# A change to a kernel

A Trainium2 kernel in raw Bass. Each change is traced through the code before it is run; then its result is given, and at the end why.

## The inputs

From the reference program:

~~~python
kernel_name = 'mk_xattn_seq_d2_seqx_r2_98df86'
~~~

The reference program's inputs, by name, type and shape:

~~~text
x: float32 [16, 256, 512]
ctx_1024: float32 [16, 256, 512]
mask_BxSxS2_bk0: bool [16, 256, 256]
L0_xattn_qn_w: float32 [512]
L0_xattn_qn_b: float32 [512]
L0_xattn_cn_w: float32 [512]
L0_xattn_cn_b: float32 [512]
L0_xattn_n2_w: float32 [512]
L0_xattn_n2_b: float32 [512]
L0_xattn_q_w: float32 [512, 512]
L0_xattn_kv_w: float32 [512, 1024]
L0_xattn_proj_w: float32 [512, 512]
L0_xattn_proj_b: float32 [512]
L0_xattn_fc1_w: float32 [512, 2048]
L0_xattn_fc1_b: float32 [2048]
L0_xattn_fc2_w: float32 [2048, 512]
L0_xattn_fc2_b: float32 [512]
L1_xattn_Wq1: float32 [16, 512, 32]
L1_xattn_Wk1: float32 [16, 512, 32]
L1_xattn_Wv1: float32 [16, 512, 32]
L1_xattn_Wq2: float32 [16, 512, 32]
L1_xattn_Wk2: float32 [16, 512, 32]
L1_xattn_Wv2: float32 [16, 512, 32]
L1_xattn_ln1_g: float32 [512]
L1_xattn_ln1_b: float32 [512]
L1_xattn_ln2_g: float32 [512]
L1_xattn_ln2_b: float32 [512]
L1_xattn_ln3_g: float32 [512]
L1_xattn_ln3_b: float32 [512]
L1_xattn_fc1_w: float32 [512, 512]
L1_xattn_fc1_b: float32 [512]
L1_xattn_fc2_w: float32 [512, 512]
L1_xattn_fc2_b: float32 [512]
~~~

## The kernel

This version passes the check below. Parts that the changes do not touch are left out, as marked.

~~~python
import math
from contextlib import ExitStack
import numpy as np
import concourse.bass as bass
from concourse import mybir
F32 = mybir.dt.float32
F32R = mybir.dt.float32r
BF16 = mybir.dt.bfloat16
I32 = mybir.dt.int32
U8 = mybir.dt.uint8
ALU = mybir.AluOpType
ACT = mybir.ActivationFunctionType
AX_X = mybir.AxisListType.X
P = 128
B, S, C = 16, 256, 512
H = 16
DH = C // H
KC = C // P
HC = P // DH
# ... lines 20 to 26 left out
UNITS = KC * TT * 2
# ... lines 28 to 59 left out
class Signals(dict):
# ... lines 61 to 66 left out
    def clear(self):
        self.nc.clear_and_free_semaphores(list(self.values()))
BASE = 16512
KB = 1024
SLOT = 16 * KB
# ... lines 72 to 74 left out
class Room:
    def __init__(self, nc, kind, start, size):
        self.nc, self.kind, self.at, self.end = nc, kind, start, start + size
        assert self.end <= ROOM_END
    def __call__(self, name, shape, dt=F32):
        t = self.nc.alloc_sbuf_tensor_at(f"{self.kind}_{name}", shape, dt, offset=BASE + self.at)
        self.at += (math.prod(shape[1:]) * SIZE[dt] + 31) // 32 * 32
        assert self.at <= self.end, (self.kind, name)
# ... lines 83 to 114 left out
def attention_phase(nc, kind, x_src, ctx_src, mask_src, dst, mats, vecs, common, last):
    masked_ctx, causal, cross = kind == "mask", kind == "causal", kind == "cross"
    lengths = not masked_ctx
# ... lines 118 to 127 left out
    def squares(b):
        return (causal and not (isinstance(b, int) and b == 0)
                or masked_ctx and not (isinstance(b, int) and b == 0)
                or cross and not (isinstance(b, int) and b <= 1))
# ... lines 132 to 138 left out
    if masked_ctx:
# ... lines 140 to 149 left out
        prob = r("prob", [P, 4, TT, S])
        V = r("v", [P, TT, H, DH])
        z32 = r("z32", [P, KC, S])
        probT = room(5 * SLOT, SLOT)("probT", [P, 8, 512])
# ... lines 154 to 173 left out
        raw = [probT[:, 0:4, :], probT[:, 4:8, :], prob[:].rearrange("p u t s -> p u (t s)"), stage[:]]
    else:
        xT = [rest(f"xT_{part}", [P, KC, S], F32R) for part in ("hi", "lo")]
        probT = rest("probT", [P, 8, 512])
        prob = rest("prob", [P, 4, TT, S])
# ... lines 179 to 207 left out
    if causal:
# ... lines 209 to 213 left out
        raw = [room(REST + at * KB, 8 * KB)(f"raw{i}", [P, KC, C])[:] for i, at in enumerate((44, 52, 36))]
# ... lines 215 to 240 left out
    where = dict(zip(
        {"mask": ("SC0", "SC1", "SC2", "SC3", "PT", "O", "W0", "W1"),
         "causal": ("SC0", "SC1", "W1", "O", "SC2", "SC3", "W0", "PT"),
         "cross": ("SC0", "SC1", "W0", "O", "SC2", "SC3", "W1", "PT")}[kind],
        banks(nc, kind, {
            "mask": ("scores0", "scores1", "scores2", "scores3", "probsT", "attended", "work0", "work1"),
            "causal": ("scores0", "scores1", "work1", "attended", "scores2", "scores3", "work0", "probsT"),
            "cross": ("scores0", "scores1", "work0", "attended", "scores2", "scores3", "work1", "probsT")}[kind])))
    SC = [where[f"SC{i}"] for i in range(HC)]
    PT, O, W0, W1 = where["PT"], where["O"], where["W0"], where["W1"]
    HALF = C // 2
    T_BANK = (W1, O) if causal else (SC[2], SC[3], SC[2], SC[3])
    def t_bank(b, k):
        if cross and isinstance(b, int) and b == 0:
            return W1 if k == 1 else W0
        if cross and k >= 2:
            return W1 if k == 3 else W0
        return T_BANK[k]
    def turned_rows(b, k):
        if squares(b):
            return t32[k // 2][:, k % 2] if masked_ctx else t32[k][:]
        return t_bank(b, k)[:].rearrange("p (c t) -> p c t", c=2)
    def project_bank(b, t):
        return SC[2 + t] if isinstance(b, int) and b == B else W1
# ... lines 265 to 271 stand in the diff
    def where_vecs():
        if masked_ctx:
            return [(wraw[:, i, :], v) for i, v in enumerate(vecs[0:4])]
        out = [(g_rep[:], vecs[0].partition_broadcast(P)), (b_rep[:], vecs[1].partition_broadcast(P))]
        if cross:
            out += [(f1b[:], vecs[2]), (f2b[:], vecs[3].partition_broadcast(P)),
                    (g3[:], vecs[4].partition_broadcast(P)), (b3[:], vecs[5].partition_broadcast(P))]
        return out
    NV = len(where_vecs()) + (2 if cross else 0)
    WIDTH = (P, S) if causal else (S, S)
    FROM = (0, P) if causal else (0, S)
    def sync(sp):
        def load_rows(b, first=False):
            if not first:
                if masked_ctx and (not isinstance(b, int) or b > 1):
                    hold(sp, s["rows_stored"], 2 * IT * (b - 1), s)
                else:
                    hold(sp, s["t_ps"], NP * b, s)
                if cross:
                    hold(sp, s["x_seen"], b, s)
# ... lines 292 to 299 left out
        def rows_by_quads(b):
            if not isinstance(b, int) or b > 2:
                hold(sp, s["t_ps"], NP * (b - 1) + 2, s)
            for t in range(TT):
                at = x_src[bass.ds(b, 1), t * P:(t + 1) * P]
                for q in range(QUADS):
                    sp.dma_start(x_quads[t][q * QUAD:(q + 1) * QUAD],
                                 at[:, :, q * P:(q + 1) * P].rearrange("o (a j) c -> j (o a) c", j=QUAD)
                                 ).then_inc(s["x_quads_loaded"], IT)
        def rows_to_see(b):
            hold(sp, s["x_seen"], b, s)
            if isinstance(b, int) and b <= 2:
# ... lines 312 to 397 left out
        def turn(b, prev=True, nxt=True, after=True, late=True):
# ... lines 399 to 424 left out
            elif after:
                load_rows(b + 2)
            if not cross and isinstance(b, int) and b == B:
# ... lines 428 to 434 left out
        yield from turn(0, prev=False, late=False)
# ... lines 436 to 443 left out
        yield from turn(B, nxt=False, after=False)
# ... lines 445 to 450 left out
    def gpsimd(pool):
# ... lines 452 to 488 left out
        def gain(b, k):
            hold(pool, s["t_ps"], NP * b + k + 1, s)
            at = 2 * (k // 2)
            for i in range(2):
                ch = 2 * (k % 2) + i
                ins = pool.tensor_scalar(t32[k // 2][:, k % 2, i, :], t32[k // 2][:, k % 2, i, :],
                                         wcol[:, at, ch:ch + 1], wcol[:, at + 1, ch:ch + 1], ALU.mult, ALU.add)
            ins.then_inc(s["t_act"], 1)
        def turned_hi(b, k):
            if k % 2 == 0 and not (isinstance(b, int) and b == 0):
# ... lines 499 to 518 left out
        def query0(b, c):
            n = KC * b + c + 1
            if c > 0 or not isinstance(b, int) or b > 0:
# ... lines 522 to 561 left out
        def turn(b, prev=True, cur=True, nxt=True):
            if masked_ctx:
                if nxt:
                    normalise(b + 1)
                elif cur:
# ... lines 567 to 665 left out
        yield from turn(0, prev=False)
# ... lines 667 to 670 left out
        if lengths:
# ... lines 672 to 674 left out
        yield from turn(B, cur=False, nxt=False)
# ... lines 676 to 678 left out
    def scalar(act):
        def matrix_hi(i, quarters=range(KC)):
            act.wait_ge(s[f"stage_loaded{i}"], IT)
            for k in quarters:
                act.activation(W[i][:, 0, k], raw[i][:, k], ACT.Copy, scale=-SCALE if i == 0 else 1.0
                               ).then_inc(s["w_hi_done"], 1)
        def turned(b, k):
            act.wait_ge(s["t_ps"], NP * b + k + 1)
            if masked_ctx:
                at = 2 * (k // 2)
                for i in range(2):
                    ch = 2 * (k % 2) + i
                    ins = act.activation(t32[k // 2][:, k % 2, i, :], turned_rows(b, k)[:, i], ACT.Identity,
                                         scale=wcol[:, at, ch:ch + 1], bias=wcol[:, at + 1, ch:ch + 1])
                ins.then_inc(s["t_act"], 1)
                return
            if causal and k == 1 and (not isinstance(b, int) or b > 0):
                act.wait_ge(s["v_ps"], 2 * b)
            to = (xT if k < 2 else cT)[0][:, 2 * (k % 2):2 * (k % 2) + 2, :]
            act.activation(to, turned_rows(b, k), ACT.Copy).then_inc(s["t_hi"], 1)
        def qk(b, c):
            n = KC * b + c + 1
            act.wait_ge(s["qk_ps"], n)
            if c >= 2 or not isinstance(b, int) or b > 0:
                act.wait_ge(s["s_ready"], n - 2)
            elif cross:
                act.wait_ge(last["s_ready"], KC * B + c - 1)
            G = QK_BANK
            act.activation(QK[:, c % 2, 1:3, :], G[:].rearrange("p (a s) -> p a s", a=2), ACT.Copy
                           ).then_inc(s["qk_hi"], 1)
        def values(b, h):
            act.wait_ge(s["v_ps"], 2 * b + h + 1)
            if not isinstance(b, int) or b > 0:
                act.wait_ge(s["av_done"], KC * b - (0 if h else 2))
            act.activation(V[:, :, h * H // 2:(h + 1) * H // 2, :],
                           V_BANK[:].rearrange("p (t h d) -> p t h d", t=TT, d=DH), ACT.Copy
                           ).then_inc(s["v_ready"], 1)
        def exps(b, u):
            act.wait_ge(s["masked"], UNITS * b + u + 1)
            c, h = u // HC, u % HC
            for qt in range(TT):
                w = WIDTH[qt]
                ins = act.activation(prob[:, u % 4, qt, 0:w], SC[h][:, FROM[qt]:FROM[qt] + w], ACT.Exp,
                                     bias=low[:, u % 4, qt:qt + 1], scale=-1.0,
                                     accum_out=sums[:, c // 2, qt, HC * (c % 2) + h:HC * (c % 2) + h + 1])
            ins.then_inc(s["exp_done"], 1)
        def copy(b, u):
            c = u // HC
            act.wait_ge(s["pt_ready"], UNITS * b + u + 1)
# ... lines 728 to 734 stand in the diff
        def attended(b, c, n=1):
            act.wait_ge(s["av_done"], KC * b + c + n)
            act.wait_ge(s["nan_done"], KC * b + c + n)
            for i in range(n):
                at = S * ((c + i) % 2)
                act.activation(OT[(c + i) % 2][:], O[:, at:at + S], ACT.Identity,
                               bias=nan0[:, (c + i) % KC:(c + i) % KC + 1]).then_inc(s["ot_done"], 1)
        def post_hi(b, p):
            if cross:
                act.wait_ge(s["post_ps"], 2 * (b - 1) + p + 1)
                for i in range(2):
                    ch = 2 * p + i
                    ins = act.activation(x2T[0][:, ch, :], POST_BANK[p][:, i * S:(i + 1) * S], ACT.Identity,
                                         scale=gb_col[:, 0, ch:ch + 1])
            else:
                act.wait_ge(s["z_done"], KC * (b - 1) + 2 * p + 3)
                if p == 0 and (not isinstance(b, int) or b > 1):
                    act.wait_ge(s["proj_ps"], TT * (b - 1))
                ins = act.activation(zT[0][:, 2 * p:2 * p + 2, :], z32[:, 2 * p:2 * p + 2, :], ACT.Copy)
            ins.then_inc(s["post_hi"], 1)
        def last_relu(b):
            for m in range(KC):
                act.wait_ge(s["f1_ps"], 2 * (b - 1) + m + 1)
                act.activation(h32[:, m, :], END_BANK[m][:, 0:S], ACT.Relu, bias=f1c[:, m:m + 1]
                               ).then_inc(s["f1_act"], 1)
        def relu(b, p):
            act.wait_ge(s["f1_ps"], 2 * (b - 1) + p + 1)
            act.wait_ge(s["bias_done"], 1)
            for i in range(2):
                m = 2 * p + i
                ins = act.activation(h32[:, m, :], (W0 if p else W1)[:, i * S:(i + 1) * S], ACT.Relu,
                                     bias=f1c[:, m:m + 1])
# ... lines 767 to 777 stand in the diff
                copy(b, 0)
                copy(b, 1)
                copy(b, 2)
            if prev:
                post_hi(b, 1)
            if not cur:
                yield ROOM
                yield ROOM
                return
            copy(b, 3)
            if prev:
                values(b, 1)
            if not nxt:
                yield ROOM
            for u in (4, 5, 6):
                exps(b, u)
            exps(b, 7)
            qk(b, 2)
            copy(b, 4)
            copy(b, 5)
# ... lines 798 to 802 left out
            if not prev:
                values(b, 1)
            if not nxt:
                yield ROOM
            for u in (8, 9, 10):
                exps(b, u)
            pair_kept(b, 0)
            exps(b, 11)
            qk(b, 3)
# ... lines 812 to 817 left out
            for u in (12, 13, 14):
                exps(b, u)
            exps(b, 15)
            if not prev:
                matrix_hi(3)
            if nxt:
                qk(b + 1, 0)
# ... lines 825 to 831 left out
            if nxt:
                values(b + 1, 0)
            else:
                yield ROOM
        def causal_turn(b, prev, cur, nxt):
# ... lines 837 to 839 left out
            if cur and prev:
                values(b, 0)
            if not cur:
                yield ROOM
            if cur:
                for u in (0, 1, 2):
                    exps(b, u)
            if cur and prev:
                attended(b, -2, 2)
            elif prev:
                attended(b, -1)
            if cur:
                exps(b, 3)
# ... lines 853 to 855 left out
                qk(b, 2)
# ... lines 857 to 862 left out
                for u in (4, 5, 6):
                    exps(b, u)
                exps(b, 7)
                if not nxt:
                    values(b, 1)
# ... lines 868 to 872 left out
                qk(b, 3)
# ... lines 874 to 878 left out
            elif cur:
                yield ROOM
            if cur:
# ... lines 882 to 889 left out
                exps(b, 8)
                if not nxt:
                    yield ROOM
                exps(b, 9)
                if nxt:
                    values(b, 1)
                exps(b, 10)
                attended(b, 0, 2)
                exps(b, 11)
# ... lines 899 to 905 left out
            if nxt:
                qk(b + 1, 0)
            if cur:
# ... lines 909 to 913 left out
                exps(b, 12)
                exps(b, 13)
                exps(b, 14)
                if not nxt:
                    attended(b, 2)
                exps(b, 15)
# ... lines 920 to 923 left out
            if cur and nxt:
                copy(b, 14)
                qk(b + 1, 1)
            elif cur:
# ... lines 928 to 930 left out
            copy(b, -1)
            attended(b, -1)
            post_hi(b, 0)
            post_hi(b, 1)
            last_relu(b)
        def cross_turn(b, prev, cur, nxt):
            if prev:
                copy(b, -1)
            if cur and prev:
                for u in (0, 1, 2):
                    exps(b, u)
            if prev:
                attended(b, -2, 2)
            if cur:
                exps(b, 3)
                qk(b, 2)
                copy(b, 0)
                copy(b, 1)
                copy(b, 2)
                values(b, 0)
# ... lines 951 to 964 stand in the diff
                values(b, 1)
            if prev:
                post_hi(b, 0)
                post_hi(b, 1)
            if cur:
                exps(b, 8)
                if nxt and not prev:
                    turned(b + 1, 2)
                exps(b, 9)
                if nxt and not prev:
                    turned(b + 1, 3)
                exps(b, 10)
                exps(b, 11)
                if prev:
                    values(b, 1)
                copy(b, 8)
            if prev:
                relu(b, 0)
            if cur:
# ... lines 984 to 993 left out
            if cur:
                if not prev:
                    copy(b, 11)
                exps(b, 12)
                exps(b, 13)
                exps(b, 14)
                if not nxt:
                    attended(b, 2)
                if nxt and not prev:
                    qk(b + 1, 0)
                exps(b, 15)
            if nxt and prev:
                qk(b + 1, 0)
# ... lines 1007 to 1011 left out
            if nxt:
                qk(b + 1, 1)
# ... lines 1014 to 1018 left out
        if masked_ctx:
# ... lines 1020 to 1032 left out
            qk(0, 0)
            exps(0, 0)
            values(0, 0)
            for u in (1, 2, 3):
                exps(0, u)
            qk(0, 1)
            yield OPENED
        if causal:
# ... lines 1041 to 1049 left out
            qk(0, 0)
            values(0, 0)
            qk(0, 1)
            yield OPENED
        if cross:
# ... lines 1055 to 1061 left out
            qk(0, 0)
            yield OPENING
            qk(0, 1)
            yield OPENING
            for u in (0, 1, 2):
                exps(0, u)
# ... lines 1068 to 1082 left out
    def vector(dve):
# ... lines 1084 to 1092 left out
        def turn_over(b, k):
# ... lines 1094 to 1101 left out
            if cross:
# ... lines 1103 to 1105 left out
                if isinstance(b, int) and b == 2:
# ... lines 1107 to 1120 left out
            if isinstance(b, int) and b == 0:
                dve.wait_ge(last["t_act"], KC * MLP_TURNS)
            elif not isinstance(b, int) or b > 1:
# ... lines 1124 to 1127 left out
        def front(b):
            dve.wait_ge(s["x_loaded"], IT * (b + 1))
            if masked_ctx and isinstance(b, int) and b == 0:
# ... lines 1131 to 1144 left out
            elif masked_ctx:
# ... lines 1146 to 1179 left out
        def cuts(b, c):
# ... lines 1181 to 1183 left out
            dve.tensor_scalar(cut[:, c % 2, :], PT[:, 0:S], 0.0, None, ALU.not_equal, ALU.add,
                              accum_out=lens[:, one]).then_inc(s["len_ready"], 1)
            dve.wait_ge(s["len_ready"], n)
# ... lines 1187 to 1191 left out
        def mask_floats(b):
            dve.wait_ge(s["m_loaded"], IT * (b + 1))
            if not isinstance(b, int) or b > 0:
                dve.wait_ge(s["masked"], UNITS * b)
# ... lines 1196 to 1199 left out
        def masks_and_minima(b, u):
# ... lines 1201 to 1205 left out
            if cross:
                dve.wait_ge(s["s_ready"], KC * b + c + 1)
                ins = dve.tensor_reduce(low[:, u % 4, :], SC[h][:].rearrange("p (t k) -> p t k", t=TT), AX_X,
                                        ALU.min)
            else:
                for qt in range(TT):
                    at = slice(FROM[qt], FROM[qt] + WIDTH[qt])
                    extra = tri[:, at] if causal else mask[:, qt, :]
                    ins = dve.tensor_tensor_reduce(SC[h][:, at], SC[h][:, at], extra, 1.0, F32_MAX, ALU.add,
                                                   ALU.min, low[:, u % 4, qt:qt + 1])
            ins.then_inc(s["masked"], 1)
        def over_sums(b, p):
            dve.wait_ge(s["exp_done"], UNITS * b + 2 * HC * (p + 1))
# ... lines 1219 to 1221 left out
        def normed(b, p):
            dve.wait_ge(s["z_ps"], 2 * b + p + 1)
            at = 2 * (p % 2)
            dve.tensor_tensor(z32[:, at:at + 2, :], OT[:].rearrange("p (c s) -> p c s", c=2),
                              O[:].rearrange("p (c s) -> p c s", c=2), ALU.mult).then_inc(s["z_done"], 2)
        def attended(b, c, n=1):
            dve.wait_ge(s["z_ps"], KC * b + c + n)
            c = c % KC
            some, at = slice(HC * (c % 2), HC * (c % 2 + n)), S * (c % 2)
            own = rs[:, :, some]
            chain.done(dve.reciprocal(own, sums[:, c // 2, :, some]))
            chain.wait()
            chain.done(dve.tensor_tensor(own, own, m_cur[:].unsqueeze(2).to_broadcast([P, TT, HC * n]), ALU.mult))
            chain.wait()
            dve.tensor_tensor(z[:, :, c * P:(c + n) * P].rearrange("p t (h d) -> p t h d", h=HC * n),
                              O[:, at:at + n * S].rearrange("p (t h d) -> p t h d", t=TT, h=HC * n),
                              own.unsqueeze(3).to_broadcast([P, TT, HC * n, DH]), ALU.mult).then_inc(s["z_done"], n)
# ... lines 1239 to 1245 left out
        def normed_rows(b, res=res):
            dve.wait_ge(s["lnrstd"], 2 * (b - 1) + 1)
            for t in range(TT):
                ins = dve.tensor_scalar(res[:, t], res[:, t], minus_mean[0][:, t:t + 1], rstd[0][:, t:t + 1],
                                        ALU.add, ALU.mult)
            ins.then_inc(s["res_done"], 1)
# ... lines 1252 to 1324 left out
        def mask_turn(b, prev, cur, nxt, after=True):
# ... lines 1326 to 1354 left out
            elif nxt:
# ... lines 1356 to 1360 left out
            elif nxt:
# ... lines 1362 to 1368 left out
            elif nxt:
# ... lines 1370 to 1392 left out
            elif nxt:
# ... lines 1394 to 1396 left out
        def causal_turn(b, prev, cur, nxt):
# ... lines 1398 to 1409 left out
            elif not cur:
# ... lines 1411 to 1413 left out
            elif prev:
# ... lines 1415 to 1480 left out
        def cross_turn(b, prev, cur, nxt, after):
            if cur and prev:
                minima(b, 0)
            if nxt and prev:
                front(b + 1)
            if cur and prev:
                cuts(b, 1)
                qk_lo(b, 2)
            if prev:
                attended(b, -2, 2)
            if cur and prev:
                rows_kept(b)
            if nxt and prev:
                rows_seen(b + 1)
            if prev:
                add_z(b)
            if cur and prev:
                minima(b, 1)
            if prev:
                row_stats()
# ... lines 1501 to 1512 stand in the diff
                turned(b + 1, 0)
            if prev:
                post_lo(b, 0)
                post_lo(b, 1)
            if cur:
                minima(b, 2, (2, 3))
            if nxt and prev:
                turned(b + 1, 1)
            if prev:
                chain.done(dve.tensor_copy(m0[:], keep[:, bass.ds((b - 1) * TT, TT)]))
                chain.wait()
            if nxt and not prev:
                turned(b + 1, 2)
                turned(b + 1, 3)
            if cur:
                cuts(b, 3)
            if not prev:
                shift_parts()
            if nxt and prev:
# ... lines 1532 to 1574 left out
        def last_sums():
            dve.wait_ge(s["exp_done"], UNITS * B)
            own = rs[:, :, HC:]
            chain.done(dve.reciprocal(own, sums[:, 1, :, HC:]))
            chain.wait()
            chain.done(dve.tensor_tensor(own, own, m_cur[:].unsqueeze(2).to_broadcast([P, TT, HC]), ALU.mult))
# ... lines 1581 to 1594 left out
        def cross_end(b):
# ... lines 1596 to 1631 left out
            for t in range(TT):
                dve.wait_ge(s["proj_ps"], TT * (b - 1) + t + 1)
                chain.done(dve.scalar_tensor_tensor(out=c_in[:, t], in0=SC[t][:], scalar=m0[:, t:t + 1],
# ... lines 1635 to 1648 left out
        def turn(b, prev=True, cur=True, nxt=True, after=True):
# ... lines 1650 to 1653 left out
            elif cross:
# ... lines 1655 to 1659 left out
        if masked_ctx:
            front(0)
            dve.wait_ge(s["columns_ps"], 1)
            dve.tensor_copy(wcol[:].rearrange("p v k -> p k v"),
                            PT[:, 0:4 * KC].rearrange("p (k v) -> p k v", k=KC)).then_inc(s["columns_ready"], 1)
# ... lines 1665 to 1734 left out
        yield from turn(0, prev=False)
# ... lines 1736 to 1745 left out
        yield from turn(B, cur=False, nxt=False)
        if cross:
            dve.sem_inc(common.s["past_cross"], 1)
    def tensor(pe):
        def turn_over(b, k):
            src = x_in if k < 2 else c_in
            if k % 2 == 0:
                if masked_ctx and k == 0 and isinstance(b, int) and b == 0:
                    pe.wait_ge(s["first_ready"], TT)
                elif masked_ctx:
                    pe.wait_ge(s["x_ready"], 4 * b + k + 2)
                elif k == 0:
# ... lines 1758 to 1767 left out
        def values(b, h, half, part=None):
            t = half
            ins = product(pe, V_BANK[:, t * HALF:(t + 1) * HALF],
                          lambda k, a: cT[a][:, k, t * P:(t + 1) * P],
                          lambda k, c: W[2][:, c, k, h * HALF:(h + 1) * HALF], part)
            if half and part != 0:
                ins.then_inc(s["v_ps"], 1)
# ... lines 1775 to 1777 left out
        def keys(b, c, half=None):
            ins = product(pe, QK_BANK[:, S:2 * S], lambda k, a: W[1][:, a, k, c * P:(c + 1) * P],
                          lambda k, p: cT[p][:, k, :], half)
            if half != 0:
                ins.then_inc(s["qk_ps"], 1)
        def energies0(b, c):
            n = KC * b + c + 1
            pe.wait_ge(s["e0_in"], n)
            if c > 0:
                turned_free(b, c - 1)
            elif not isinstance(b, int) or b > 0:
                turned_free(b - 1, KC - 1)
            if c == 1 and isinstance(b, int) and b == 0:
                pe.wait_ge(s["len_ready"], 1)
            for n, (a, p) in enumerate(PASSES):
                ins = pe.matmul(PT[:, 0:S], Q0[:, a, :], QK[:, c % 2, 2 + p, :], start=(n == 0), stop=(n == 2))
            ins.then_inc(s["e0_ps"], 1)
        def scores(b, c):
            n = KC * b + c + 1
            r = c % 2
            pe.wait_ge(s["qk_lo"], n)
            if lengths:
# ... lines 1800 to 1806 stand in the diff
                    for h in range(HC):
                        own = slice(h * DH, (h + 1) * DH)
                        ins = pe.matmul(SC[h][:, at], QK[own, r, 1 - a, qt * P:(qt + 1) * P],
                                        QK[own, r, 2 + p, 0:WIDTH[qt]], start=(m == 0),
                                        stop=(masked_ctx and m == 2))
                if lengths:
                    for h in range(HC):
                        own = slice(h * DH, (h + 1) * DH)
                        ins = pe.matmul(SC[h][:, at], ones[own, :], cut[own, r, 0:WIDTH[qt]],
                                        start=False, stop=True)
            ins.then_inc(s["s_ready"], 1)
        def turn_probs(b, u):
# ... lines 1819 to 1834 stand in the diff
        def attend(b, c, n=1):
            pe.wait_ge(s["z_done"], KC * b + c + 1)
            for c in range(c, c + n):
                pe.wait_ge(s["copied"], UNITS * b + HC * (c + 1))
                if c % 2 == 0:
                    pe.wait_ge(s["v_ready"], 2 * b + 1 + c // 2)
                at = S * (c % 2)
                for kt in range(TT):
                    q0 = P if causal and kt else 0
                    for h in range(HC):
                        ins = pe.matmul(O[h * DH:(h + 1) * DH, at + q0:at + S], V[:, kt, HC * (c % KC) + h, :],
                                        probT[:, (HC * c + h) % 8, kt * S:kt * S + S - q0],
                                        start=(kt == 0), stop=(kt == 1))
                ins.then_inc(s["av_done"], 1)
        def attended(b, c, n=1):
            pe.wait_ge(s["ot_done"], KC * b + c + n)
            for i in range(n):
                for qt in range(TT):
                    at = S * (c % 2) + (n * qt + i) * P
                    ins = pe.transpose(O[:, at:at + P], OT[(c + i) % 2][:, qt * P:(qt + 1) * P], ident[:])
            ins.then_inc(s["z_ps"], n)
        def turn_sums(b, p):
            pe.wait_ge(s["rs_done"], 2 * b + p + 1)
            pe.wait_ge(s["ot_done"], 2 * b + p + 1)
            for i in range(2):
                for qt in range(TT):
                    ins = pe.transpose(O[:, i * S + qt * P:i * S + (qt + 1) * P],
                                       rs32[:, qt, HC * i:HC * (i + 1)].rearrange("p h d -> p (h d)"), ident[:])
# ... lines 1863 to 1891 left out
        def cross_end(b):
# ... lines 1893 to 1912 left out
            for t in range(TT):
                for k in range(KC):
                    if t == 0:
                        pe.wait_ge(s["f1_lo"], 2 * (b - 1) + k + 1)
                    for n, (a, p) in enumerate(PASSES):
                        ins = pe.matmul(SC[t][:], hT[a][:, k, t * P:(t + 1) * P], W[4][:, p, k, :],
# ... lines 1919 to 1935 left out
        def scores_taken(b, u):
            pe.wait_ge(s["exp_done"], UNITS * b + u + 1)
        def mask_end(b):
            attend(b, -2, 2)
            yield ROOM
            pe.wait_ge(s["post_lo"], 2 * b - 1)
            project(b, 0, 0)
            turn_sums(b, -1)
            project(b, 1, 0)
            pe.wait_ge(s["post_lo"], 2 * b)
            project(b, 0, 1)
            project(b, 1, 1)
        def mask_turn(b, prev, cur, nxt):
            if prev:
                scores(b, 0)
                attend(b, -2, 2)
                pe.wait_ge(s["qk_lo"], KC * b + 1)
                queries(b, 1)
                keys(b, 1)
            turn_probs(b, 0)
# ... lines 1956 to 1962 stand in the diff
            if prev:
                values(b, 1, 1)
            turn_probs(b, 3)
            scores(b, 1)
            pe.wait_ge(s["qk_lo"], KC * b + 2)
            queries(b, 2)
            keys(b, 2)
            turn_probs(b, 4)
            turn_probs(b, 5)
            if prev:
# ... lines 1973 to 1979 stand in the diff
                yield ROOM
            if prev:
                project(b, 0, 1)
            else:
                values(b, 1, 1)
            turn_probs(b, 7)
            if not nxt:
                yield ROOM
            scores(b, 2)
            attend(b, 0, 2)
            pe.wait_ge(s["qk_lo"], KC * b + 3)
            queries(b, 3).then_inc(s["x_left"], 1)
            keys(b, 3)
# ... lines 1993 to 1999 stand in the diff
                yield ROOM
            if prev:
                pe.wait_ge(s["proj_read"], TT * (b - 1) + 2)
                project(b, 1, 0)
                project(b, 1, 1)
            turn_probs(b, 11)
            if not nxt:
                yield ROOM
            scores(b, 3)
            if nxt and prev:
                pe.wait_ge(s["qk_lo"], KC * (b + 1))
                pe.wait_ge(s["t_lo"], NP * (b + 1) + 2)
                queries(b + 1, 0)
                pe.wait_ge(s["t_lo"], NP * (b + 2))
                keys(b + 1, 0)
            elif nxt:
                pe.wait_ge(s["qk_lo"], KC * (b + 1))
                pe.wait_ge(s["t_lo"], NP * (b + 1) + 2)
                queries(b + 1, 0)
            turn_probs(b, 12)
            turn_probs(b, 13)
            if nxt and not prev:
                pe.wait_ge(s["t_lo"], NP * (b + 2))
                keys(b + 1, 0)
            if nxt:
                if prev:
                    pe.wait_ge(s["proj_read"], TT * b + 1)
# ... lines 2027 to 2033 stand in the diff
            else:
                yield ROOM
            turn_probs(b, 15)
        def causal_turn(b, prev, cur, nxt):
            if prev:
                turn_probs(b, -1)
            if cur:
                scores(b, 0)
            else:
                yield ROOM
            if cur and prev:
                attend(b, -2, 2)
            if not cur:
                attend(b, -1)
                yield ROOM
                yield ROOM
                attended(b, -1)
                return
            pe.wait_ge(s["qk_lo"], KC * b + 2)
            queries(b, 2)
            turn_probs(b, 0)
            energies0(b, 1)
            keys(b, 2, 0)
            turn_probs(b, 1)
# ... lines 2058 to 2064 stand in the diff
            turn_probs(b, 3)
            scores(b, 1)
            if not nxt:
# ... lines 2068 to 2083 stand in the diff
            else:
                yield ROOM
            turn_probs(b, 7)
            if not nxt:
                yield ROOM
            scores(b, 2)
            attend(b, 0, 2)
            if nxt:
                pe.wait_ge(s["t_lo"], NP * (b + 1) + 1)
                pe.wait_ge(s["qk_lo"], KC * (b + 1))
                queries(b + 1, 0, 0)
            energies0(b, 3)
            if nxt:
                pe.wait_ge(s["t_lo"], NP * (b + 2))
                queries(b + 1, 0, 1)
            else:
                yield ROOM
                yield ROOM
            turn_probs(b, 8)
            if nxt:
# ... lines 2104 to 2110 stand in the diff
            else:
                yield ROOM
            turn_probs(b, 11)
            scores(b, 3)
            if not nxt:
                attend(b, 2)
            if nxt:
                pe.wait_ge(s["qk_lo"], KC * (b + 1) + 1)
                queries(b + 1, 1)
# ... lines 2120 to 2138 stand in the diff
                values(b + 1, 0, 1)
        def cross_turn(b, prev, cur, nxt):
            if prev:
                turn_probs(b, -1)
                scores(b, 0)
                attend(b, -2, 2)
                pe.wait_ge(s["qk_lo"], KC * b + 2)
                queries(b, 2)
                keys(b, 2)
                turn_probs(b, 0)
            if cur and prev:
                energies0(b, 1)
                pe.wait_ge(s["proj_read"], TT * (b - 1) + 1)
                values(b, 0, 0)
                turn_probs(b, 1)
# ... lines 2154 to 2160 stand in the diff
            if cur:
                scores(b, 1)
                pe.wait_ge(s["qk_lo"], KC * b + 3)
                queries(b, 3)
                keys(b, 3)
                turn_probs(b, 4)
            if cur:
                energies0(b, 2)
                turn_probs(b, 5)
            if nxt and not prev:
                scores_taken(b, 6)
# ... lines 2172 to 2182 stand in the diff
                pe.wait_ge(s["t_lo"], NP * (b + 1) + 2)
                scores(b, 2)
                pe.wait_ge(s["v_ready"], 2 * b + 2)
                turn_over(b + 1, 2)
# ... lines 2187 to 2194 stand in the diff
                    pe.wait_ge(s["qk_lo"], KC * (b + 1))
                else:
                    pe.wait_ge(s["f1_lo"], 2 * (b - 1))
                post_turn(b - 1, 0)
                pe.wait_ge(s["z_done"], KC * b + 1)
                post_turn(b - 1, 1)
            if cur:
                energies0(b, 3)
                if prev:
                    values(b, 1, 1)
            if prev:
                feed1(b, 0, (0,))
            if cur:
                if not prev:
                    pe.wait_ge(last["z_done"], KC * B + 1)
                attend(b, 0, 2)
                turn_probs(b, 8)
            if prev:
                feed1(b, 0, (1,))
# ... lines 2214 to 2220 stand in the diff
                feed1(b, 1, (0,))
                attended(b, 0, 2)
                feed1(b, 1, (1,))
            else:
                attended(b, 0, 2)
                pe.wait_ge(s["t_lo"], NP * (b + 2))
                shift_through()
            if cur:
                turn_probs(b, 11)
                scores(b, 3)
                if not nxt:
                    attend(b, 2)
            if nxt:
                if prev:
                    pe.wait_ge(s["f1_act"], 2 * (b - 1) + 1)
                    pe.wait_ge(s["t_lo"], NP * (b + 1) + 2)
                else:
                    pe.wait_ge(s["bias_done"], 1)
                queries(b + 1, 0)
                if prev:
                    pe.wait_ge(s["t_lo"], NP * (b + 2))
                keys(b + 1, 0)
            if cur:
                turn_probs(b, 12)
            if prev:
                pe.wait_ge(s["f1_lo"], 2 * b)
                feed2(b, 0)
            else:
                pe.wait_ge(s["bias_done"], 1)
            if cur:
                if not nxt:
                    attended(b, 2)
                turn_probs(b, 13)
            if nxt:
                pe.wait_ge(s["qk_lo"], KC * (b + 1) + 1)
                queries(b + 1, 1)
                energies0(b + 1, 0)
# ... lines 2258 to 2267 stand in the diff
                turn_probs(b, 14)
            if nxt and prev:
                keys(b + 1, 1)
            elif nxt:
                keys(b + 1, 1, 1)
        def turn(b, prev, cur, nxt):
            if cross and not cur:
                cross_end(b)
            elif cross:
                cross_turn(b, prev, cur, nxt)
            elif masked_ctx and not cur:
                yield from mask_end(b)
            else:
                yield from (mask_turn if masked_ctx else causal_turn)(b, prev, cur, nxt)
        def first_queries():
            first_product(QK_BANK[:, 0:S], 0, lambda k, a: W[0][:, a, k, 0:P], lambda k, p: xT[p][:, k, :], 0)
        def first_keys():
            first_product(QK_BANK[:, S:2 * S], 1, lambda k, a: W[1][:, a, k, 0:P], lambda k, p: cT[p][:, k, :],
                          NP - 2).then_inc(s["qk_ps"], 1)
        def first_values():
            pe.wait_ge(s["w_lo_done"], 3 * KC)
            values(0, 0, 0)
            values(0, 0, 1)
        if masked_ctx:
            pe.wait_ge(s["pool_setup"], 1)
            pe.wait_ge(s["vec_loaded"], IT * NV)
            for k in range(KC):
                for q in range(QUADS):
                    ins = pe.matmul(PT[q * QUAD:(q + 1) * QUAD, 4 * k:4 * k + 4],
# ... lines 2297 to 2308 left out
            values(0, 0, 0)
            scores(0, 0)
            values(0, 0, 1)
            queries(0, 1)
            keys(0, 1)
            yield OPENED
        if causal:
# ... lines 2316 to 2323 left out
            keys(0, 1)
            yield OPENED
        if cross:
            pe.wait_ge(last["v_ready"], 2 * B)
# ... lines 2328 to 2344 left out
            keys(0, 0)
# ... lines 2346 to 2349 left out
            pe.wait_ge(last["copied"], UNITS * (B - 1) + 12)
            energies0(0, 0)
            keys(0, 1, 0)
            yield OPENING
            keys(0, 1, 1)
            pe.wait_ge(s["len_ready"], 1)
            yield OPENING
            pe.wait_ge(last["exp_done"], UNITS * B)
            pe.wait_ge(last["copied"], UNITS * B - 2)
# ... lines 2359 to 2363 left out
            keys(0, 2)
            turn_probs(0, 0)
            pe.wait_ge(last["copied"], UNITS * B)
            energies0(0, 1)
            pe.wait_ge(s["w_lo_done"], 3 * KC)
            values(0, 0, 0)
# ... lines 2370 to 2385 left out
def mlp_phase(nc, x_src, dst, normed, w1, w2, n_w, n_b, b1, b2, common, last):
# ... lines 2387 to 2410 left out
    for n, bank in enumerate(banks(nc, "mlp", ("acc2", "acc3", "turned0", "turned1", "acc0", "acc1", "f1_0", "f1_1"))):
# ... lines 2412 to 2424 left out
    def sync(sp):
# ... lines 2426 to 2429 left out
        def normed_rows(b):
            hold(sp, s["xn_ready"], NT * (b + 1), s)
            sp.dma_start(n_t[bass.ds(b, 1)].rearrange("o p t c -> p (o t) c"), xn[:]).then_inc(s["xn_kept"], IT)
            hold(sp, s["t_ps"], KC * b, s)
            hold(sp, s["xn_kept"], IT * b, s)
            for q in range(QUADS):
                sp.dma_start(by_quad[q * QUAD:(q + 1) * QUAD],
                             n_q[bass.ds(b, 1), :, q * P:(q + 1) * P].rearrange("o (a j) f -> j (o a) f", j=QUAD)
                             ).then_inc(s["quads_loaded"], IT)
# ... lines 2439 to 2457 left out
        def turn(b, last=False):
            if not last:
# ... lines 2460 to 2463 left out
                if isinstance(b, int) and b == 0:
                    sp.wait_ge(s["w_lo"], 8)
                normed_rows(b + 1)
# ... lines 2467 to 2497 left out
    def scalar(act):
        def matrix_hi(i, quarters=range(4)):
            act.wait_ge(s[f"stage_loaded{i % 2}"], IT * (i // 2 + 1))
            for k in quarters:
                act.activation(part_of(0, i)[:, k, :], stage[:, i % 2, k, :], ACT.Copy).then_inc(s["w_hi"], 1)
# ... lines 2503 to 2561 left out
    def vector(dve):
# ... lines 2563 to 2574 left out
        def apply(b):
            dve.wait_ge(s["rstd_ready"], b + 1)
            if not isinstance(b, int) or b > 1:
                dve.wait_ge(s["xn_kept"], IT * (b - 1))
            elif b == 1:
# ... lines 2580 to 2675 left out
    def tensor(pe):
# ... lines 2677 to 2695 left out
        def down(b, m, first=False):
# ... lines 2697 to 2699 left out
            for t in range(NT):
                if first and m == 0:
                    if t == 0:
                        pe.wait_ge(last["copied"], HC * KC * B)
                    elif t == 1:
# ... lines 2705 to 2712 left out
                elif t == NT - 1:
# ... lines 2714 to 2748 left out
def two_layers(nc, a, out):
# ... lines 2750 to 2758 left out
    normed = nc.dram_tensor("normed_rows", [B, S, C], F32).ap()
# ... lines 2760 to 2821 left out
~~~

## The check

Each version is built for the chip and then run in the instruction-level simulator with its race detector on. The run must end, and the outputs must be finite and agree with the reference within bounds. A version can fail by a data race, a semaphore race, a deadlock, NaN or inf, wrong values, a read of memory that it has not written, or a refusal by the build. The simulator fills memory that was never written with NaN and refuses most reads of bytes that still belong to an earlier tile. The race detector takes semaphore waits and drains, with what follows from them, as order. Queue order serves between TensorE's matmuls and transposes, except in the row-tile case below; on another engine it does not order a compute instruction's write after an earlier compute instruction's read, whatever the distance. It also counts as data races, when nothing orders them, two engines on one PSUM bank and 32-partition quadrant, reads included; two matmuls from different row tiles of one tiling mode into one bank and quadrant; and two Pool instructions in which different Q7 cores both read or both write the same 16 partitions, the cores being counted from each operand's start partition. A wait on an engine's compute instruction covers its earlier compute instructions. Most reads of SBUF or PSUM bytes last written under another tensor's name are refused, padding included.

## Change 1, to the kernel above

~~~diff
--- before.py
+++ after.py
@@ -265,7 +265,11 @@
     QK_BANK = W1 if cross else W0
     V_BANK = W0 if cross else W1
     POST_BANK = (W1, O) if cross else (SC[2], O)
-    PT_BANK = (SC[0], SC[1], PT, PT)
+    def shared(b):
+        return isinstance(b, int) and (b == B - 1 or cross and b == 0)
+    def probs_bank(b, u):
+        h = u % HC
+        return PT if h == 3 or h == 2 and shared(b) else SC[h]
     END_BANK = (W0, PT, SC[2], SC[3])
     s = Signals(nc, kind)
     stored = common.s[f"{kind}_stored"]
@@ -728,7 +732,7 @@
             if u % HC == 0 and (c >= 2 or not isinstance(b, int) or b > 0):
                 act.wait_ge(s["av_done"], KC * b + c - 1)
             n = sum(WIDTH)
-            act.activation(probT[:, u % 8, 0:n], PT_BANK[u % HC][:, 0:n], ACT.Copy).then_inc(s["copied"], 1)
+            act.activation(probT[:, u % 8, 0:n], probs_bank(b, u)[:, 0:n], ACT.Copy).then_inc(s["copied"], 1)
         def pair_kept(b, p):
             act.wait_ge(s["av_done"], KC * b + 2 * p + 2)
             act.activation(OT[:], O[:], ACT.Copy).then_inc(s["ot_done"], 1)
@@ -767,11 +771,12 @@
             ins.then_inc(s["f1_act"], 1)
         def mask_turn(b, prev, cur, nxt):
             if cur and prev:
-                for u in (0, 1, 2):
-                    exps(b, u)
+                exps(b, 0)
+                exps(b, 1)
             if prev:
                 pair_kept(b, -1)
             if cur and prev:
+                exps(b, 2)
                 exps(b, 3)
                 qk(b, 1)
             if cur:
@@ -951,14 +956,24 @@
                 copy(b, 3)
                 for u in (4, 5, 6):
                     exps(b, u)
-                exps(b, 7)
-                qk(b, 3)
-                copy(b, 4)
-                copy(b, 5)
+                if not prev:
+                    exps(b, 7)
+                    qk(b, 3)
+                    copy(b, 4)
+                    copy(b, 5)
+                else:
+                    copy(b, 4)
+                    exps(b, 7)
+                    copy(b, 5)
+                    copy(b, 6)
+                    qk(b, 3)
             if nxt:
                 turned(b + 1, 0)
+            if cur and prev:
+                copy(b, 7)
+            if nxt:
                 turned(b + 1, 1)
-            if cur:
+            if cur and not prev:
                 copy(b, 6)
                 copy(b, 7)
             if not prev:
@@ -1501,12 +1516,13 @@
                 ln_var(b, 0)
             if cur:
                 cuts(b, 2)
+            if prev:
+                normed_rows(b)
+            if cur:
                 qk_lo(b, 3)
             if nxt and not prev:
                 turned(b + 1, 0)
                 turned(b + 1, 1)
-            if prev:
-                normed_rows(b)
             if cur:
                 minima(b, 2, (0, 1))
             if nxt and prev:
@@ -1800,7 +1816,7 @@
                 pe.wait_ge(s["cut_ready"], n)
             if c > 0 or not isinstance(b, int) or b > 0:
                 pe.wait_ge(s["exp_done"], UNITS * b + HC * c)
-                pe.wait_ge(s["copied"], UNITS * b + HC * c - 2)
+                pe.wait_ge(s["copied"], UNITS * b + HC * c - 1)
             for qt in range(TT):
                 at = slice(FROM[qt], FROM[qt] + WIDTH[qt])
                 for m, (a, p) in enumerate(PASSES):
@@ -1819,16 +1835,22 @@
             n = UNITS * b + u + 1
             h = u % HC
             pe.wait_ge(s["exp_done"], n)
-            if h == 3:
+            if h == (2 if shared(b) else 3):
+                probs_free(b, u // HC)
+            if h == 3 and (shared(b) or u < 0 and (cross or isinstance(b, int) and b == B)):
                 pe.wait_ge(s["copied"], n - 1)
             at = 0
             for kt in range(TT):
                 for qt in range(TT):
                     if kt * P < WIDTH[qt]:
-                        ins = pe.transpose(PT_BANK[h][:, at:at + P], prob[:, u % 4, qt, kt * P:(kt + 1) * P],
+                        ins = pe.transpose(probs_bank(b, u)[:, at:at + P], prob[:, u % 4, qt, kt * P:(kt + 1) * P],
                                            ident[:])
                         at += P
             ins.then_inc(s["pt_ready"], 1)
+        def probs_free(b, c):
+            turned_free(b, c)
+            if lengths and not (isinstance(b, int) and KC * b + c + 1 >= KC * B):
+                pe.wait_ge(s["len_ready"], KC * b + c + 2)
         def turned_free(b, c):
             if c > 0 or not isinstance(b, int) or b > 0:
                 pe.wait_ge(s["copied"], UNITS * b + HC * c)
@@ -1956,7 +1978,6 @@
             turn_probs(b, 1)
             if prev:
                 turn_sums(b, -1)
-            turned_free(b, 0)
             turn_probs(b, 2)
             pe.wait_ge(s["v_ready"], 2 * b + 1)
             values(b, 1, 0)
@@ -1973,7 +1994,6 @@
                 pe.wait_ge(s["post_lo"], 2 * b)
                 pe.wait_ge(s["v_ready"], 2 * b + 2)
                 project(b, 0, 0)
-            turned_free(b, 1)
             turn_probs(b, 6)
             if not nxt:
                 scores_taken(b, 7)
@@ -1993,7 +2013,6 @@
             turn_probs(b, 8)
             turn_probs(b, 9)
             turn_sums(b, 0)
-            turned_free(b, 2)
             turn_probs(b, 10)
             if not nxt:
                 scores_taken(b, 11)
@@ -2027,7 +2046,6 @@
                 else:
                     pe.wait_ge(s["v_ready"], 2 * b + 2)
                 values(b + 1, 0, 0)
-            turned_free(b, 3)
             turn_probs(b, 14)
             if nxt:
                 values(b + 1, 0, 1)
@@ -2058,7 +2076,6 @@
             if prev:
                 attended(b, -2, 2)
             keys(b, 2, 1)
-            pe.wait_ge(s["len_ready"], KC * b + 2)
             turn_probs(b, 2)
             pe.wait_ge(s["v_ready"], 2 * b + 1)
             values(b, 1, 0)
@@ -2068,16 +2085,18 @@
                 values(b, 1, 1)
             pe.wait_ge(s["qk_lo"], KC * b + 3)
             queries(b, 3)
+            if nxt:
+                keys(b, 3, 0)
             energies0(b, 2)
             turn_probs(b, 4)
-            keys(b, 3, 0)
+            keys(b, 3, 1 if nxt else 0)
             turn_probs(b, 5)
-            keys(b, 3, 1)
+            if not nxt:
+                keys(b, 3, 1)
             if nxt:
                 values(b, 1, 1, 0)
             else:
                 yield ROOM
-            pe.wait_ge(s["len_ready"], KC * b + 3)
             turn_probs(b, 6)
             if nxt:
                 values(b, 1, 1, 1)
@@ -2104,7 +2123,6 @@
                 keys(b + 1, 0)
             turn_probs(b, 9)
             attended(b, 0, 2)
-            pe.wait_ge(s["len_ready"], KC * b + 4)
             turn_probs(b, 10)
             if nxt:
                 values(b + 1, 0, 0)
@@ -2120,19 +2138,16 @@
             else:
                 yield ROOM
             if nxt:
+                keys(b + 1, 1, 0)
                 energies0(b + 1, 0)
             turn_probs(b, 12)
             if nxt:
-                keys(b + 1, 1, 0)
+                keys(b + 1, 1, 1)
             else:
                 yield ROOM
             turn_probs(b, 13)
             if not nxt:
                 attended(b, 2)
-            if nxt:
-                keys(b + 1, 1, 1)
-                pe.wait_ge(s["len_ready"], KC * (b + 1) + 1)
-            else:
                 yield ROOM
             turn_probs(b, 14)
             if nxt:
@@ -2154,7 +2169,6 @@
             if prev:
                 attended(b, -2, 2)
             if cur:
-                pe.wait_ge(s["len_ready"], KC * b + 2)
                 turn_probs(b, 2)
                 values(b, 0, 1)
                 turn_probs(b, 3)
@@ -2172,11 +2186,14 @@
                 turn_over(b + 1, 0)
                 scores_taken(b, 7)
                 turn_over(b + 1, 1)
-            if cur:
+            if cur and not prev:
                 pe.wait_ge(s["v_ready"], 2 * b + 1)
                 values(b, 1, 0)
-                pe.wait_ge(s["len_ready"], KC * b + 3)
                 turn_probs(b, 6)
+            elif cur:
+                turn_probs(b, 6)
+                pe.wait_ge(s["v_ready"], 2 * b + 1)
+                values(b, 1, 0)
             if cur and not prev:
                 values(b, 1, 1)
                 turn_probs(b, 7)
@@ -2187,8 +2204,8 @@
                 pe.wait_ge(s["qk_lo"], KC * (b + 1))
                 turn_over(b + 1, 3)
             elif cur:
+                turn_probs(b, 7)
                 scores(b, 2)
-                turn_probs(b, 7)
             if prev:
                 pe.wait_ge(s["res_done"], b)
                 if cur:
@@ -2214,7 +2231,6 @@
             if cur:
                 turn_probs(b, 9)
             if cur:
-                pe.wait_ge(s["len_ready"], KC * b + 4)
                 turn_probs(b, 10)
             pe.wait_ge(s["v_ready"], 2 * b + 2)
             if prev:
@@ -2258,10 +2274,6 @@
             if prev:
                 pe.wait_ge(s["proj_read"], TT * (b - 1) + 2)
                 feed2(b, 1)
-            if nxt:
-                pe.wait_ge(s["len_ready"], KC * (b + 1) + 1)
-            elif cur:
-                turned_free(b, 3)
             if nxt and not prev:
                 keys(b + 1, 1, 0)
             if cur:
~~~

### Trace

1. Hunks in diff order.
 - 265: `PT_BANK` becomes `probs_bank(b, u)`. h=0,1 use SC[0], SC[1]; h=3 uses PT; h=2 moves from PT to SC[2] unless `shared(b)`.
 - 728: `copy` reads `probs_bank`.
 - 767: mask ScalarE puts `pair_kept(b, -1)` before exps 2.
 - 951: cross ScalarE reorders copies 4 to 7, exps 7, qk 3 and turned.
 - 1501: cross VectorE moves `normed_rows(b)` before `qk_lo(b, 3)`.
 - 1800: `scores` waits `copied` at HC*c - 1 instead of - 2.
 - 1819: `turn_probs` takes `probs_free` at h=3 (h=2 if shared), a conditional n-1 wait, and the new bank.
 - 1956, 1973, 1993, 2027: mask loses `turned_free`.
 - 2058, 2068, 2104, 2120: causal loses `len_ready` waits; key halves move.
 - 2154, 2172, 2187, 2214, 2258: cross loses `len_ready` waits; turn_probs 6 and 7 move.

2. Sizes. DH = 512/16 = 32, HC = 4, KC = 4, so UNITS = 16 with TT = 2. A unit transposes at most 512 fp32 columns, one 2 KiB bank, so SC[2] holds it. The bank is legal for TensorE writing and ScalarE reading.

3. Is SC[2] free for unit 2? `turn_probs` waits `exp_done >= n`, n = UNITS*b+3, so the exponential of that very head has read SC[2]. The next `scores(b, 1)` waits `copied >= 16b+3`, covering units 0 to 2. At c=0, b=5: 80-1 = 79 covers unit 78, which is h=2 of batch 4. Closed by the changed constant.

4. Do other users of SC[2] collide? Mask and cross turn rows through `T_BANK`. Mask has `squares(b)` for b > 0, so only batch 0 uses it. Cross batch 1 is turned in turn 0, where k=0 lands in SC[2] after `scores_taken(b, 6)`; `shared(0)` sends unit 6 to PT there. In turn B-1 the next phase opens: mlp's `turned0` is mask's SC2 position, and `shared(B-1)` keeps unit copies off it. `project_bank` uses SC[2] only at b == B. The uses in cross turn 0 and in turn B-1 close by `shared`.

5. Within a shared batch, do units 2 and 3 overwrite each other in PT? For h=2 `probs_free` waits `copied >= 16b+4c`, and for h=3 `shared(b)` waits `copied >= n-1`. In turn B, `turn_probs(B, -1)` has shared false, but `isinstance(b, int) and b == B` adds n-1 = 255, which covers unit 14 of the last batch. Cross turn 1 has n-1 = 15 through `cross`. Closed.

6. Mask reorder. Exps 2 now follows `pair_kept(b, -1)`, which needs `av_done` from `attend(b, -2, 2)`. TensorE issues that right after `scores(b, 0)`, before turn_probs 2, and it does not need exps 2 of the new batch. No cycle. The removed `turned_free(b, c)` calls return inside turn_probs 3, 7, 11, 15 or, shared, in 2, 6, 10, 14.

7. Cross reorder, middle b=5. ScalarE: copy 4, exps 7, copy 5, copy 6, qk 3, turned, copy 7. TensorE: turn_probs 4, energies0 2, turn_probs 5, turn_probs 6, values, turn_probs 7, scores 2. Copy 6 needs turn_probs 6, whose wait is exp_done 87. turn_probs 7 needs exp_done 88 and `len_ready` 23, from `cuts(b, 2)`, which precedes `normed_rows` on VectorE. scores 2 needs copied 87, reached by copy 6. The producer of `lnrstd` is left out; no printed line makes a cycle.

8. Key reorder in causal. `queries(b, 3)` has already begun overwriting `QK_BANK`, and `keys(b, 3, 0)` follows in the same bank's other half, with the same TensorE order for its accumulation. energies0 uses PT. Closed by the `qk_lo` wait before `queries`.

9. Now the removed `len_ready` waits. PT is also written by `energies0`, and `cuts` reads `PT[:, 0:S]` on VectorE before incrementing `len_ready`. A later transpose into PT must come after that read. For `turn_probs(b, 3)`, c=0, unshared: `len_ready >= 4b+2`, which covers `cuts(b, 1)`. For shared h=2, the same. For `turn_probs(b, -1)` in the steady loop: c = -1//4 = -1, so the wait is `len_ready >= 4b+1`, which covers `cuts(b, 0)`. Those close.

10. Does `turn_probs(B-1, -1)` also take that wait? b = 15 as an int, u = -1, h = 3. `shared(15)` is true although the unit belongs to batch 14. The test `h == (2 if shared(b) else 3)` is 3 == 2: false, so `probs_free` is skipped. The next test is true and waits `copied >= n-1`, with n = 240, so 239. Its only other wait is `exp_done >= 240`. The bank is PT.

11. What stood in PT? In turn 14 causal issues `energies0(15, 0)`, then turn_probs 12, 13, 14. Those three go to SC[0], SC[1], SC[2] and wait for no `len_ready`; the old `len_ready >= KC*(b+1)+1` before unit 14 is gone. `values(b + 1, 0, 1)` follows, then turn 15 starts with `turn_probs(b, -1)`. Cross likewise issues `energies0(b + 1, 0)`, turn_probs 14, keys, then `turn_probs(b, -1)`. So the new transpose can reach PT while VectorE's `cuts(15, 0)` still reads it.

12. Could another wait cover that read? `copied` 239 comes from ScalarE copy 14, behind exps 15. That needs `masked` 240, from VectorE minima of unit 15. It covers `cuts(15, 0)` only if VectorE issues that before the last minimum. The tail of both VectorE turns is left out. The printed cross order puts minima(b, 0) before cuts(b, 1), and minima(b, 2, (2, 3)) before cuts(b, 3), which points to cuts after minima(b, 3). `scores(15, 0)` waits `cut_ready`, but comes after the transpose in both turns. No printed wait closes the read.

13. Consequence: TensorE write against VectorE read on one PSUM bank and all four quadrants. The Trainium skill's PSUM page states that any two engines there need a semaphore, by bank × quadrant. Values may also go wrong if the cut is overwritten, but the unordered pair is met first. The other changes show no earlier fault. The forecast is a data race at the entry to turn B-1, with doubt left by the unprinted VectorE tail.

Verdict before the run: it fails with a data race (chance of passing: 27 in 100).

### Result

The version failed with a data race.

~~~text
PsumBankConflict: PSUM bank conflict (core 0): PE WRITE(causal_probsT) and the earlier DVE READ(causal_probsT) both use PSUM bank 7, partitions 0-31, and nothing orders them: the earlier instruction is DVE instruction #3686 and engine PE is only synchronized with DVE instructions through #3684.
Prior Instruction I-6836 : DVE TensorScalarPtr wait:S[causal_e0_ps]>=R[DVE_tmp_6815] out=[dt.float32r@causal_cut_139_set:[[512, 128], [1, 256]], dt.float32@causal_lens_140_set:[[4, 128], [1, 1]]] in=[dt.float32@causal_probsT_set:[[512, 128], [1, 256]], 0] op0=AluOpType.not_equal reverse0=False op1=AluOpType.add reverse1=False apply_transpose=False is_tensor_scalar_addr=False is_scalar_tensor_tensor=False is_tensor_tensor_scan=False negate_second_output=False  update:S[causal_len_ready]++1
Current Instruction I-8673 :  PE Matmult wait:S[causal_copied]>=239 out=[dt.float32@causal_probsT_set:[[512, 128], [1, 128]]] in=[dt.float32@all_ident_49_set:[[128, 128], [1, 128]], dt.float32@causal_prob_125_set+1536:[[2048, 128], [1, 128]]] start_tensor_calc=True stop_tensor_calc=True is_transpose=True tile_size=(128, 128) tile_position=(0, 0) 
~~~

## Trying a fix

Steps 10 and 11 found it. The PE transpose in bank 7 (causal_probsT), waiting for causal_copied >= 239, is `turn_probs(15, -1)`; DVE #3686, beyond the covered #3684, is the PT read in `cuts(15, 0)`. It needs `len_ready` 61, skipped because `shared(15)` misclassifies unit -1.

~~~diff
--- before.py
+++ after.py
@@ -1836,5 +1836,5 @@
             h = u % HC
             pe.wait_ge(s["exp_done"], n)
-            if h == (2 if shared(b) else 3):
+            if h == (2 if shared(b) and u >= 0 else 3):
                 probs_free(b, u // HC)
             if h == 3 and (shared(b) or u < 0 and (cross or isinstance(b, int) and b == B)):
~~~

Unit -1 at b = 15 now calls `probs_free(15, -1)`: `copied` >= 236 and, with lengths, `len_ready` >= 60 - 1 + 2 = 61, exactly the increment of `cuts(15, 0)`. Its `energies0` stands earlier on TensorE, so no cycle is seen; steady turns take the same wait. The same line serves cross. Units 2 and 3 stay as they were. The remaining doubt is the reordered cross phase, which the first fault hid. Chance of passing: 77 in 100.

The patched version passed the check.

The run confirms that the added wait orders the transpose after the read, and that the check meets no later fault; the patched version was not run on a chip. The patch cures the fault. `copied` >= 236 adds nothing beside 239. The change's wait for 239 stays at b = 15, although unit 14 of batch 14 lies in SC[2], so some overlap allowed in earlier causal turns is still given up there.

## Why change 1 failed

The deciding rule is that two engines on one PSUM bank and quadrant must be ordered, a read against a write included; it stands in the Trainium skill's PSUM page. Before the change, the wait for `len_ready` in front of `turn_probs(b, 14)` also ordered the next turn's unit -1, through TensorE's queue order. A chip gains nothing that orders the pair: an overlap raises `PSUM_COLLISION` and can corrupt the read (not run).

The trace in hindsight. The forecast was right. Steps 10 and 11 decided it: the skipped `probs_free` and the removed `len_ready` wait.

Step 12 rested on left-out VectorE lines and inferred that `cuts(15, 0)` follows the last minimum. The result fits this for causal: the waits left in front of the transpose do not cover the read.

Step 11 named the same gap in cross. The failing run stopped in causal, so the gap was not tested there. The patched version closes it with the same line, since the wait for 61 is taken in both phases.

To carry over. When removed waits are gathered into a helper chosen by batch number, evaluate the choice for deferred units such as u = -1, where the turn number and the unit's own batch differ, at the turn where the predicate flips.
